# A change to a kernel

A Trainium2 kernel in raw Bass. Each change is traced through the code before it is run; then its result is given, and at the end why.

## The inputs

From the reference program:

~~~python
kernel_name = 'mk_gnn_preln_d1_gnn_r32_4738a3'
~~~

The reference program's inputs, by name, type and shape:

~~~text
x: float32 [3125, 128]
src: int32 [103125]
dst: int32 [103125]
L0_gnn_W_in: float32 [128, 256]
L0_gnn_b_in: float32 [256]
L0_gnn_router_W: float32 [3, 512, 8]
L0_gnn_router_b: float32 [3, 8]
L0_gnn_weak_W: float32 [3, 4, 256, 256]
L0_gnn_weak_b: float32 [3, 4, 256]
L0_gnn_strong_W1: float32 [3, 4, 256, 512]
L0_gnn_strong_b1: float32 [3, 4, 512]
L0_gnn_strong_W2: float32 [3, 4, 512, 256]
L0_gnn_strong_b2: float32 [3, 4, 256]
L0_gnn_conf_W: float32 [3, 256, 1]
L0_gnn_conf_b: float32 [3, 1]
L0_gnn_W_out: float32 [256, 128]
L0_gnn_b_out: float32 [128]
~~~

## The kernel

This version passes the check below. Parts that the changes do not touch are left out, as marked.

~~~python
import concourse.bass as bass
from concourse import mybir
from contextlib import ExitStack
F32 = mybir.dt.float32
F32R = mybir.dt.float32r
BF16 = mybir.dt.bfloat16
F16 = mybir.dt.float16
I32 = mybir.dt.int32
U32 = mybir.dt.uint32
ACT = mybir.ActivationFunctionType
ALU = mybir.AluOpType
AX = mybir.AxisListType
P = 128
EPS = 1e-5
def gnn_program(nc, x, edges, dst, w_in, b_in, route_w, route_b, pieces, weak_b, b1, b2, w_out, b_out, out):
    N, IN = x.shape
    E = edges.shape[0]
    LAYERS, _, KR, NE1 = route_w.shape
    NE = NE1 - 1
    NWEAK = weak_b.shape[1]
    NSTRONG = NE - NWEAK
    WQ = pieces.shape[1]
    KH = KR // 2
    H = KH * P
    KF = b1.shape[2] // NSTRONG
    OUT = w_out.shape[2]
    NB = (N + P - 1) // P
    LROWS = N - (NB - 1) * P
    WIN = 16
    CH = 5
    PCH = 2
    CAP = CH * P
    GROUPS = (N + WIN - 1) // WIN
    GP = P // WIN
    GBODY = 2 * GP
    SLOTS = GBODY * CH
    MW = NB * WIN
# ... lines 38 to 49 stand in the diff
    starts_dram = nc.dram_tensor("starts_scratch", (2 * P,), I32)
    at_upper_dram = nc.dram_tensor("at_upper_scratch", (NB, P, NB * P), BF16)
    slot_x = nc.dram_tensor("slot_inputs", (XROWS, H), F32)
    slot_y = nc.dram_tensor("slot_results", (YROWS, H), F32)
    with ExitStack() as ctx:
        def sb(name, shape, dt, c=ctx):
            return c.enter_context(nc.sbuf_tensor(name, list(shape), dt))
        def sem(name):
            return ctx.enter_context(nc.semaphore(name))
        h_hi = sb("h_hi", [P, NB, H], F32R)
        h_lo = sb("h_lo", [P, NB, H], F32R)
        h_logits = sb("h_logits", [P, NB, NE1], F32)
        rdeg = sb("rdeg", [P, NB], F32)
        route_sb = sb("route_sb", [P, LAYERS, KR, NE1], F32)
        route_b_sb = sb("route_b_sb", [1, LAYERS, NE1], F32)
# ... lines 65 to 69 left out
        region_0 = sb("region_0", [P, NE], F32)
# ... lines 71 to 73 left out
        bank = [ctx.enter_context(nc.psum_tensor(f"bank{i}", [P, 512], F32)) for i in range(8)]
        held = sem("held")
        def hold(eng, s, value):
            eng.wait_ge(s, value)
            eng.sem_inc(held, 1)
# ... lines 79 to 84 left out
        def parts_of_block(dve, b, u):
# ... lines 86 to 88 left out
            nc.vector.tensor_tensor(lo, h_new[:, u], hi, ALU.subtract).then_inc(parts_done, 1)
        def keep_block(act, n, b, u, logits=True):
# ... lines 91 to 94 left out
            if logits:
                hold(act, hl_done, n + 3)
                nc.scalar.activation(h_logits[:, bass.ds(b, 1)].rearrange("p o e -> p (o e)"),
                                     bank[4 + u][:, 0:NE1], ACT.Copy).then_inc(hl_kept, 1)
# ... lines 99 to 114 left out
        with ExitStack() as c1:
# ... lines 116 to 143 left out
            ed = sb1("ed", [P, 2, SLOTS, 2], I32)
# ... lines 145 to 148 left out
            col = sb1("col", [P, SLOTS], F32)
# ... lines 150 to 168 left out
            y_ready = sem("y_ready")
# ... lines 170 to 179 left out
            ed_in = [sem("ed_in0"), sem("ed_in1")]
            keys_ready = sem("keys_ready")
# ... lines 182 to 188 left out
            piece_free = sem("piece_free")
# ... lines 190 to 194 left out
            BODIES = TRIPS
            @block.sync
            def _(sp):
                sp.dma_start(x_all[:, 0:NB - 1], x[0:(NB - 1) * P, :].rearrange("(b p) f -> p b f", p=P)).then_inc(x_in, 16)
                sp.wait_ge(s_zero, 1)
                sp.dma_start(x_all[0:LROWS, NB - 1], x[(NB - 1) * P:N, :]).then_inc(x_in, 16)
# ... lines 201 to 204 left out
                sp.dma_start(b_in_sb[:], b_in.rearrange("(o f) -> o f", o=1).to_broadcast([P, H])).then_inc(s_wait, 16)
# ... lines 206 to 214 left out
                def fetch(b, par, count):
                    hold(sp, keys_ready, b + 1)
                    with sp.Fori(0, count) as g:
                        first = sp.value_load(start_row[0:1, bass.ds(b * GBODY + g, 1)], min_val=0, max_val=E - CAP)
                        sp.dma_start(ed[:, par, bass.ds(g * CH, CH), :],
                                     edges[bass.ds(first, CAP), :].rearrange("(p k) two -> p k two", k=CH)
                                     ).then_inc(ed_in[par], 16)
                def store(k, slot, uses):
                    hold(sp, rdeg_ready, k + 3)
                    sp.dma_start(at_dram[bass.ds(k, 1)].rearrange("o p c -> p (o c)"),
                                 piece[:, slot].rearrange("p s d -> p (s d)")).then_inc(at_stored[slot], 16)
# ... lines 226 to 239 stand in the diff
                    if par == 0:
                        sp.wait_ge(ed_in[0], 16 * GBODY * (BODIES // 2))
                        fetch(BODIES, 0, LASTG)
                store(NB - 1, 0, BODIES + 1)
            @block.gpsimd
            def _(pool):
# ... lines 246 to 265 left out
                nc.gpsimd.affine_select(out=identf[:], in_=identf[:], compare_op=ALU.not_equal, fill=1.0,
                                        base=0, pattern=[[-1, P]], channel_multiplier=1)
                nc.gpsimd.affine_select(out=before_b[:], in_=before_b[:], compare_op=ALU.is_gt, fill=0.0,
                                        base=0, pattern=[[1, P]], channel_multiplier=-1)
                pool.drain().then_inc(s_const, 1)
                pool.wait_ge(idx_ready, 1)
                for k in range(2):
                    nc.gpsimd.indirect_dma_start(
                        out=rows_i[:, k, :], out_offset=None, in_=dst.rearrange("(p k) -> p k", p=ROWS),
                        in_offset=bass.IndirectOffsetOnAxis(ap=row_idx[:, k:k + 1], axis=0),
                        bounds_check=ROWS - 1, oob_is_err=False).then_inc(rows_in[k], 16)
# ... lines 277 to 292 left out
            def _(act):
                act.sem_inc(win_evac, 4)
                act.sem_inc(hT_ready, 2)
                act.sem_inc(hl_kept, 2)
                act.sem_inc(h0_ready, 2)
                act.wait_ge(s_const, 1)
                act.wait_ge(var_ready, 1)
                nc.scalar.activation(std[:], mv[:, :, 1], ACT.Sqrt, bias=epsc[:, 0:1]).then_inc(std_ready, 1)
                def relu(b):
                    act.wait_ge(yT_done, b + 1)
                    act.wait_ge(proj_done, b + 1)
                    nc.scalar.activation(h0[:, b % 2], bank[b % 2][:, 0:P], ACT.Relu).then_inc(h0_ready, 1)
# ... lines 305 to 309 left out
                def evacuate(n, gi, slot):
                    act.wait_ge(win_done, n + 5)
                    nc.scalar.activation(piece[:, slot, :, (gi % GP) * WIN:(gi % GP + 1) * WIN],
                                         bank[gi % 4][:, 0:MW].rearrange("p (s d) -> p s d", d=WIN),
                                         ACT.Copy).then_inc(win_evac, 1)
# ... lines 315 to 327 stand in the diff
                act.wait_ge(s_cleared, 4 * BODIES * 16)
            @block.vector
            def _(dve):
                dve.sem_inc(keys_ready, 2)
                dve.sem_inc(rdeg_ready, 2)
# ... lines 333 to 347 left out
                nc.vector.tensor_scalar(row_idx[:], full_rows[:], float(ROWS - 1), None, ALU.min).then_inc(idx_ready, 1)
# ... lines 349 to 351 left out
                for b in range(NB):
                    nc.vector.tensor_scalar(x_all[:, b, :], x_all[:, b, :], mv[:, b, 0:1], rstd[:, b:b + 1],
                                            ALU.subtract, ALU.mult).then_inc(y_ready, 1)
# ... lines 355 to 363 left out
                nc.vector.tensor_scalar(start_i[:], start_f[:], float(E - CAP), None, ALU.min).then_inc(start_ready, 1)
# ... lines 365 to 372 left out
                def keys(b, par, n):
# ... lines 374 to 386 left out
                    dve.drain().then_inc(keys_ready, 1)
# ... lines 388 to 402 left out
                def reciprocal_degree(k, slot):
# ... lines 404 to 406 left out
                    nc.vector.reciprocal(rdeg[:, bass.ds(k, 1)], rdeg[:, bass.ds(k, 1)]).then_inc(rdeg_ready, 1)
                with dve.Fori(0, BODIES // 2) as i:
                    for par in range(2):
                        dve.wait_ge(ed_in[par], 16 * GBODY * (i + 1))
# ... lines 411 to 416 left out
                dve.wait_ge(ed_in[0], 16 * (GBODY * (BODIES // 2) + LASTG))
# ... lines 418 to 426 left out
            def _(pe):
                pe.sem_inc(win_done, 4)
                pe.sem_inc(proj_done, 2)
                pe.sem_inc(hT_done, 2)
                pe.sem_inc(hl_done, 2)
                pe.sem_inc(deg_done, 2)
# ... lines 433 to 438 left out
                def transpose_x(b):
                    pe.wait_ge(y_ready, b + 1)
# ... lines 441 to 486 left out
        with ExitStack() as cg:
# ... lines 488 to 522 left out
            def _(sp):
# ... lines 524 to 526 left out
                with sp.Else():
                    sp.dma_start(g_ed[:], edges.rearrange("(p k) two -> p k two", p=ROWS)).then_inc(g_in, 16)
                    sp.sem_inc(g_free, 1)
                    with sp.Fori(0, NB) as b:
# ... lines 531 to 536 left out
                        sp.sem_inc(g_free, 1)
# ... lines 538 to 551 left out
            def _(dve):
# ... lines 553 to 555 left out
                with dve.Else():
                    dve.sem_inc(g_taken, 1)
                    dve.wait_ge(g_const, 1)
                    dve.wait_ge(g_in, 16)
                    src, to = g_ed[:, :, 0], g_ed[:, :, 1]
# ... lines 561 to 601 left out
            def _(pe):
# ... lines 603 to 605 left out
                with pe.Else():
                    pe.sem_inc(g_mult, 1)
# ... lines 608 to 614 left out
                    with pe.Fori(0, NB) as b:
                        hold(pe, g_taken, b + 1)
                        edge_of_block(True)
                        with pe.Fori(0, NCH) as c:
# ... lines 619 to 621 left out
                                nc.tensor.matmul(bank[j][:, 0:w], g_hot_s[:], g_hot_m[:, 512 * j:512 * j + w],
                                                 start=False, stop=False, skip_group_check=True)
                            nc.tensor.matmul(bank[BANKS][:, 0:1], g_hot_d[:], onesb[0:ROWS, 0:1], start=False, stop=False,
# ... lines 625 to 635 stand in the diff
        GFIRST, GOTHER = (NB - 1) // GOT + 1, (NB - 1) // GOT
        FIRST, SECOND = TRIPS + 1, TRIPS
        SC = 5
        assert NB % SC == 0
        def join(eng, n):
            eng.drain().then_inc(phase_end, 1)
# ... lines 642 to 653 stand in the diff
                for v in range(GOT):
                    collect(pool, y_got, l, GOT * i + v, v)
            collect(pool, y_got, l, NB - 1, 0, LROWS)
        def combine(dve, y_got, l, b, v, i, rows=P):
            n = NB * (l + 1) + b
            R = slice(0, rows)
            hold(dve, got[v], 32 * ((GOTHER if v else GFIRST) * l + i + 1))
            hold(dve, hT_done, n + 1)
            for k, part in enumerate((h_hi, h_lo)):
                nc.vector.scalar_tensor_tensor(y_got[R, v, k], y_got[R, v, k], g_all[R, bass.ds(b, 1), k],
                                               part[R, bass.ds(b, 1)].rearrange("p o f -> p (o f)"), ALU.mult, ALU.add)
            dve.drain()
            nc.vector.tensor_tensor(h_new[R, v % 2], y_got[R, v, 0], y_got[R, v, 1], ALU.add).then_inc(new_ready, 1)
        def in_pairs(eng, step):
            with eng.Fori(0, TRIPS) as i:
                for u in range(2):
                    step(2 * i + u, u, i)
            step(NB - 1, 0, TRIPS)
        with ExitStack() as c2:
            def sb2(name, shape, dt):
                return sb(name, shape, dt, c2)
# ... lines 675 to 687 stand in the diff
            stage = stage_f[:].rearrange("p (u f) -> p u f", u=2)
            x_rows = stage_f[:, 0:2 * H].rearrange("p (s f) -> p s f", s=2)
            v = stage_f[:, 2 * H:2 * H + 2 * TOK].rearrange("p (u n) -> p u n", u=2)
            w_hi = sb2("w_hi", [P, WQ, 512], F32R)
            w_lo = sb2("w_lo", [P, WQ, 512], F32R)
            bias = sb2("bias", [P, NE, H], F32)
            b1_sb = sb2("b1_sb", [P, NSTRONG * KF], F32)
            lg = sb2("lg", [P, NE1], F32)
            top = sb2("top", [P, 8], F32)
            idx = sb2("idx", [P, 8], U32)
# ... lines 698 to 709 left out
            slot_now = sb2("slot_now", [P, 2, 2], U32)
# ... lines 711 to 713 left out
            shift = sb2("shift", [P, NE], F32)
            taken = sb2("taken", [P, NE], F32)
            taken_i = sb2("taken_i", [P, NE], I32)
# ... lines 717 to 720 left out
            plan = sb2("plan", [1, 4 * NE], I32)
            zeroed = sem("zeroed")
# ... lines 723 to 731 left out
            agg_ready = sem("agg_ready")
            agg_free = sem("agg_free")
# ... lines 734 to 746 left out
            xl_ready = sem("xl_ready")
            unit_done = sem("unit_done")
            hi_ready = sem("hi_ready")
# ... lines 750 to 774 stand in the diff
                    join(eng, 3 * l + 1)
                    phase_b(l, False)
                    join(eng, 3 * l + 2)
                    phase_c(l)
                    join(eng, 3 * l + 3)
                phase_a(LAYERS - 1)
                join(eng, 3 * LAYERS - 2)
                phase_b(LAYERS - 1, True)
            assert TRIPS - 1 == 1 + WQ // 2
            def blocks_of_a(eng, step):
                step(0, 0, 0, None, 0)
                step(0, 1, 1, None, 1)
                with eng.Fori(1, TRIPS - 1) as i:
                    step(i, 2 * i, 0, 2 * i - 2, None)
                    step(i, 2 * i + 1, 1, 2 * i - 1, None)
                step(TRIPS - 1, NB - 3, 0, None, None)
                step(TRIPS - 1, NB - 2, 1, None, None)
                step(TRIPS, NB - 1, 0, None, NB - 1)
            def uses(l, b_turn, u):
                return (SECOND if u else FIRST) * l + b_turn
            @block.sync
            def _(sp):
# ... lines 797 to 813 left out
                def phase_a(l):
# ... lines 815 to 818 left out
                    def fast(i, b, u, q, end):
                        if end not in (0, 1):
                            load(b, u, uses(l, i, u))
# ... lines 822 to 833 left out
                def phase_b(l, last):
                    def rows(X, first):
                        hold(sp, xT_done, X + 1)
                        sp.dma_start(x_rows[:], slot_x[bass.ds(first, TOK), :].rearrange("(s p) f -> p s f", p=P)
# ... lines 838 to 854 stand in the diff
                    nc.gpsimd.dma_start(bias[:, NWEAK:NE, :], b2[bass.ds(l, 1)].to_broadcast([P, NSTRONG, H])
                                        ).then_inc(small_in, 16)
                    nc.gpsimd.dma_start(b1_sb[:], b1[bass.ds(l, 1)].rearrange("o p u -> p (o u)")).then_inc(small_in, 16)
                    def scatter(b, u, uses, rows=P):
                        n = NB * l + b
                        hold(pool, slot_ready, n + 1)
# ... lines 861 to 867 stand in the diff
                    with pool.Fori(0, TRIPS) as i:
# ... lines 869 to 875 stand in the diff
                act.sem_inc(aT_ready, 2)
# ... lines 877 to 887 stand in the diff
                        nc.scalar.activation(w_hi[:, bass.ds(q, 1)].rearrange("p o f -> p (o f)"), stage[:, u],
                                             ACT.Copy).then_inc(w_hi_done, 1)
                    def convert(m, u, use, upper=False):
                        hold(act, at_in[u], 16 * (use + 1))
                        hold(act, pass_done, m + 1)
                        at = at_in_sb[:, u].rearrange("p s d -> p (s d)")
                        if upper:
                            at = at.bitcast(BF16)
                        for c in range(NB // SC):
                            cols = slice(c * SC * P, (c + 1) * SC * P)
                            last = nc.scalar.activation(at_r[:, u].rearrange("p s d -> p (s d)")[:, cols], at[:, cols],
                                                        ACT.Copy)
                            last.then_inc(at_ready, 1)
                        act.drain().then_inc(at_used[u], 1)
                    def transposed(b, u):
                        hold(act, aT_done, NB * l + b + 1)
                        nc.scalar.activation(aT[:, u].rearrange("p k n -> p (k n)"), bank[2 + u][:, 0:H], ACT.Copy
# ... lines 905 to 917 left out
                    def general(i, b, u, q, end):
                        n = NB * l + b
                        convert(2 * n, 0, n)
                        convert(2 * n + 1, 1, n, upper=True)
# ... lines 922 to 926 left out
                    with act.If(slow == 0):
                        convert(NB * l, 0, uses(l, 0, 0))
                        blocks_of_a(act, fast)
                    with act.Else():
                        blocks_of_a(act, general)
                    act.nop()
# ... lines 933 to 963 stand in the diff
            @block.vector
            def _(dve):
                dve.sem_inc(combined, GOT)
                dve.sem_inc(w_split, 2)
                dve.sem_inc(agg_ready, 2)
                dve.sem_inc(lg_taken, 1)
                dve.sem_inc(lo_ready, 2)
                dve.sem_inc(y_ready, 2)
                dve.wait_ge(zeroed, 1)
                def phase_a(l):
                    nc.vector.tensor_copy(next_slot[:], region_0[:])
                    dve.drain()
                    def weights(u, q):
                        hold(dve, w_hi_done, WQ * l + q + 1)
                        at = bass.ds(q, 1)
                        nc.vector.tensor_tensor(w_lo[:, at].rearrange("p o f -> p (o f)"), stage[:, u],
                                                w_hi[:, at].rearrange("p o f -> p (o f)"), ALU.subtract).then_inc(w_split, 1)
                    def mean(b, u):
# ... lines 982 to 988 stand in the diff
                        dve.wait_ge(lg_done, n + 1)
                        nc.vector.tensor_tensor(lg[:], bank[4][:, 0:NE1],
                                                h_logits[:, bass.ds(b, 1)].rearrange("p o e -> p (o e)"), ALU.add
# ... lines 992 to 994 left out
                        nc.vector.tensor_scalar(dz[:, 1:2], lg[:, NE:NE1], -1.0, None, ALU.mult)
                        dve.drain()
                        nc.vector.max_index(idx[:], top[:], lg[:, 0:NE])
                        nc.vector.tensor_tensor(dz[:, 0:1], top[:, 1:2], top[:, 0:1], ALU.subtract)
# ... lines 999 to 1008 left out
                        nc.vector.tensor_tensor(member[R], hots[R, 0], hots[R, 1], ALU.add).then_inc(member_ready, 1)
                    def place(b, u):
                        n = NB * l + b
                        hold(dve, ex_ready, n + 1)
                        nc.vector.tensor_scalar(den[:], ex[:], 1.0, None, ALU.add)
# ... lines 1014 to 1016 left out
                        nc.vector.tensor_tensor(gt[:, 0:1], rec[:, 0:1], rec[:, 1:2], ALU.mult)
                        hold(dve, rank_done, n + 1)
                        nc.vector.tensor_tensor(pos[:], bank[5][:, 0:NE], next_slot[:], ALU.add)
                        dve.drain()
                        nc.vector.tensor_tensor(gt[:, 1:2], gt[:, 0:1], ex[:, 0:1], ALU.mult)
                        nc.vector.tensor_tensor(prod[:], hots[:], pos[:].unsqueeze(1).to_broadcast([P, 2, NE]), ALU.mult)
                        nc.vector.tensor_tensor(next_slot[:], bank[5][:, NE:2 * NE], next_slot[:], ALU.add)
                        dve.drain()
# ... lines 1025 to 1030 stand in the diff
                    def step(i, b, u, q, end):
                        mean(b, u)
                        if q is not None:
                            weights(u, q)
                        if end != 0:
                            place(b - 1, 1 - u)
                        choose(b, end == NB - 1)
                    blocks_of_a(dve, step)
# ... lines 1039 to 1047 stand in the diff
                    nc.vector.tensor_copy(sums[0][:, NE:2 * NE], plan_f[:, 0:NE])
                    dve.drain()
                    for k, step_ in enumerate((1, 2, 4)):
                        a, b = sums[k % 2], sums[(k + 1) % 2]
                        nc.vector.tensor_tensor(b[:, NE:2 * NE], a[:, NE:2 * NE], a[:, NE - step_:2 * NE - step_], ALU.add)
                        dve.drain()
                    s = sums[1]
                    nc.vector.tensor_scalar(plan_f[:, NE:2 * NE], s[:, NE - 1:2 * NE - 1], tiles_before[:, 0:1], None, ALU.add)
# ... lines 1056 to 1062 stand in the diff
                    nc.vector.tensor_tensor(tiles_before[:], tiles_before[:], s[:, 2 * NE - 1:2 * NE], ALU.add)
                    dve.drain()
                    nc.vector.tensor_copy(plan[:], plan_f[0:1, :])
# ... lines 1066 to 1068 left out
                    nc.vector.tensor_tensor(moved[:], moved[:], shift[:].unsqueeze(1).to_broadcast([P, 2 * NB, NE]), ALU.mult)
                    dve.drain()
                    nc.vector.tensor_reduce(idx_all[:], moved[:], AX.X, ALU.add)
# ... lines 1072 to 1101 stand in the diff
                        combine(dve, y_got, l, b, v, i, rows)
                        dve.drain().then_inc(combined, 1)
                        parts_of_block(dve, b, v % 2)
                    with dve.Fori(0, (NB - 1) // GOT) as i:
                        for v in range(GOT):
                            step(GOT * i + v, v, i)
                    step(NB - 1, 0, (NB - 1) // GOT, LROWS)
                layers(phase_a, phase_b, phase_c, dve)
            @block.tensor
            def _(pe):
                slow = pe.value_load(slow_flag[0:1, 0:1], min_val=0, max_val=1)
                pe.sem_inc(pass_done, 2)
                pe.sem_inc(xT_done, 1)
                def phase_a(l):
# ... lines 1116 to 1137 left out
                    def aggregate(i, b, u, end, both):
# ... lines 1139 to 1156 left out
                        pe.sem_inc(agg_done, 1)
# ... lines 1158 to 1161 left out
                    pe.nop()
                    ranks(NB - 2)
                    transpose_mean(NB - 1, 0)
# ... lines 1165 to 1186 stand in the diff
                                last.then_inc(y_done, 1)
                            return
# ... lines 1189 to 1201 stand in the diff
                                if s == 0:
                                    hold(pe, lo_ready, KF * S + f + 3)
                                q = NWEAK + KH * NSTRONG + (e - NWEAK) * (KF // 2) + f // 2
                                cols = slice((f % 2) * H, (f % 2 + 1) * H)
                                for j, (a, w) in enumerate(((act_hi, w_hi), (act_lo, w_hi), (act_hi, w_lo))):
                                    last = nc.tensor.matmul(bank[3 + s][:, 0:H], a[:, f, s * P:(s + 1) * P],
# ... lines 1208 to 1214 stand in the diff
                        n = NB * (l + 1) + b
                        transpose_block(pe, n, u)
                        logits_of_block(pe, n, u, l + 1)
                    in_pairs(pe, step)
                layers(phase_a, phase_b, phase_c, pe)
        with ExitStack() as c3:
            L = LAYERS - 1
            x_all = sb("x_out", [P, NB, OUT], F32, c3)
            y_got = sb("y_got", [P, GOT, 2, H], F32, c3)
            w_out_sb = sb("w_out_sb", [P, KH, OUT], F32, c3)
# ... lines 1225 to 1233 left out
            def _(sp):
                sp.dma_start(x_all[:, 0:NB - 1], x[0:(NB - 1) * P, :].rearrange("(b p) f -> p b f", p=P)).then_inc(o_in, 16)
                sp.dma_start(x_all[0:LROWS, NB - 1], x[(NB - 1) * P:N, :]).then_inc(o_in, 16)
# ... lines 1237 to 1243 left out
                sp.dma_start(out[(NB - 1) * P:N, :], x_all[0:LROWS, NB - 1]).then_inc(o_stored, 16)
# ... lines 1245 to 1258 left out
            def _(dve):
                dve.sem_inc(o_ready, 2)
# ... lines 1261 to 1265 left out
                def finish(b, u, rows=P):
                    hold(dve, o_done, b + 1)
                    at = x_all[0:rows, bass.ds(b, 1)].rearrange("p o f -> p (o f)")
                    nc.vector.tensor_tensor(at, at, bank[4 + u][0:rows, 0:OUT], ALU.add).then_inc(o_ready, 1)
# ... lines 1270 to 1296 left out
def kernel(**inputs):
# ... lines 1298 to 1301 left out
    L, NS, H, F = a["strong_W1"].shape
    NW = a["weak_W"].shape[1]
    NE = NW + NS
# ... lines 1305 to 1308 left out
    first = a["strong_W1"].reshape(L, NS * 2, P, F)
# ... lines 1310 to 1332 left out
~~~

## The check

Each version is built for the chip and then run in the instruction-level simulator with its race detector on. The run must end, and the outputs must be finite and agree with the reference within bounds. A version can fail by a data race, a semaphore race, a deadlock, NaN or inf, wrong values, a read of memory that it has not written, or a refusal by the build. The simulator fills memory that was never written with NaN and refuses most reads of bytes that still belong to an earlier tile.

## Change 1, to the kernel above

~~~diff
--- before.py
+++ after.py
@@ -38,12 +38,13 @@
     ROWS = 125
     ROWLEN = E // ROWS
     TOK = 2 * P
-    REGION = -(-N // TOK) * TOK
+    PAIR = 2 * TOK
+    REGION = -(-N // PAIR) * PAIR
     TRIPS = (NB - 1) // 2
     XR = -(-(NE * REGION + TOK) // (2 * TRIPS * P))
     XROWS = XR * 2 * TRIPS * P
-    LTILES = 2 * N // TOK + NE
-    YR = -(-(LTILES + 1) * TOK // (2 * TRIPS * P))
+    LPAIRS = (2 * N + NE * (PAIR - 1)) // PAIR
+    YR = -(-(LPAIRS * PAIR + TOK) // (2 * TRIPS * P))
     YROWS = YR * 2 * TRIPS * P
     assert ROWS * ROWLEN == E and NB % 2 == 1 and KH == 2 and WQ <= 2 * TRIPS and WQ % 2 == 0
     at_dram = nc.dram_tensor("at_scratch", (NB, P, NB * P), F16)
@@ -226,14 +227,14 @@
                     hold(sp, at_stored[slot], 16 * uses)
                     sp.sem_inc(piece_free, 1)
                 sp.sem_inc(piece_free, 2)
-                fetch(0, 0, GBODY)
-                fetch(1, 1, GBODY)
+                fetch(0, 0, GBODY // 2)
+                fetch(1, 1, GBODY // 2)
                 with sp.Fori(0, BODIES // 2 - 1) as i:
                     for par in range(2):
                         store(4 * i + 2 * par, 0, 2 * i + par + 1)
                         store(4 * i + 2 * par + 1, 1, 2 * i + par + 1)
                         hold(sp, ed_in[par], 16 * GBODY * (i + 1))
-                        fetch(2 * i + 2 + par, par, GBODY)
+                        fetch(2 * i + 2 + par, par, GBODY // 2)
                 for par in range(2):
                     store(NB - 5 + 2 * par, 0, BODIES - 1 + par)
                     store(NB - 4 + 2 * par, 1, BODIES - 1 + par)
@@ -315,13 +316,31 @@
                 def clear(slots, per, k):
                     act.dma_start(slots[bass.ds(k * per * P, per * P), :].rearrange("(p r) f -> p r f", p=P),
                                   zero[:].unsqueeze(1).to_broadcast([P, per, H])).then_inc(s_cleared, 16)
-                with act.Fori(0, BODIES) as i:
+                def fetch(b, par, g):
+                    first = act.value_load(start_row[0:1, bass.ds(b * GBODY + g, 1)], min_val=0, max_val=E - CAP)
+                    act.dma_start(ed[:, par, g * CH:(g + 1) * CH, :],
+                                  edges[bass.ds(first, CAP), :].rearrange("(p k) two -> p k two", k=CH)
+                                  ).then_inc(ed_in[par], 16)
+                act.wait_ge(start_in, 16)
+                for par in range(2):
+                    for g in range(GBODY // 2, GBODY):
+                        fetch(par, par, g)
+                def turn(b, par, more):
+                    if more:
+                        hold(act, keys_ready, b + 3)
                     for k in range(2):
-                        clear(slot_x, XR, 2 * i + k)
-                        clear(slot_y, YR, 2 * i + k)
-                        act.wait_ge(piece_free, 2 * i + k + 1)
+                        clear(slot_x, XR, 2 * b + k)
+                        clear(slot_y, YR, 2 * b + k)
+                        act.wait_ge(piece_free, 2 * b + k + 1)
                         for gi in range(GP):
-                            evacuate((2 * i + k) * GP + gi, gi, k)
+                            if more and gi % 2:
+                                fetch(b + 2, par, GBODY // 2 + (k * GP + gi) // 2)
+                            evacuate((2 * b + k) * GP + gi, gi, k)
+                with act.Fori(0, BODIES // 2 - 1) as i:
+                    for par in range(2):
+                        turn(2 * i + par, par, True)
+                for par in range(2):
+                    turn(BODIES - 2 + par, par, False)
                 act.wait_ge(piece_free, NB)
                 for gi in range(LASTG):
                     evacuate(2 * BODIES * GP + gi, gi, 0)
@@ -625,11 +644,12 @@
                                              skip_group_check=True).then_inc(g_mult, 1)
                         edge_of_block(False).then_inc(g_sum, 1)
                 pe.nop()
+        slot_here = sem("slot_here")
         combined = sem("combined")
         phase_end = sem("phase_end")
         g_all = sb("g_all", [P, NB, 2], F32)
         slots_all = sb("slots_all", [P, 2 * NB], U32)
-        slot_get = sb("slot_get", [P, 2, 2], U32)
+        slot_get = sb("slot_get", [P, 4, 2], U32)
         GOT = 4
         assert (NB - 1) % GOT == 0
         got = [sem(f"got{i}") for i in range(GOT)]
@@ -642,12 +662,12 @@
             hold(eng, phase_end, 5 * n)
         def collect(pool, y_got, l, b, v, rows=P):
             hold(pool, combined, NB * l + b + 1)
-            nc.gpsimd.tensor_copy(slot_get[:, v % 2], slots_all[:, bass.ds(2 * b, 2)])
-            pool.drain()
+            nc.gpsimd.tensor_copy(slot_get[:, v], slots_all[:, bass.ds(2 * b, 2)]).then_inc(slot_here, 1)
+            hold(pool, slot_here, NB * l + b + 1)
             for k in range(2):
                 nc.gpsimd.indirect_dma_start(
                     out=y_got[0:rows, v, k], out_offset=None, in_=slot_y[:],
-                    in_offset=bass.IndirectOffsetOnAxis(ap=slot_get[0:rows, v % 2, k:k + 1], axis=0),
+                    in_offset=bass.IndirectOffsetOnAxis(ap=slot_get[0:rows, v, k:k + 1], axis=0),
                     bounds_check=YROWS - 1, oob_is_err=False).then_inc(got[v], 16)
         def collect_all(pool, y_got, l):
             with pool.Fori(0, (NB - 1) // GOT) as i:
@@ -675,13 +695,15 @@
             at_in_sb = sb2("at_in_sb", [P, 2, NB, P], F16)
             shared = sb2("shared", [P, 2 * NB * P], F32R)
             at_r = shared[:].rearrange("p (u s d) -> p u s d", u=2, d=P)
-            x_hi = shared[:, 0:KH * TOK].rearrange("p (k n) -> p k n", k=KH)
-            x_lo = shared[:, KH * TOK:2 * KH * TOK].rearrange("p (k n) -> p k n", k=KH)
-            act_hi = shared[:, 2 * KH * TOK:2 * KH * TOK + KF * TOK].rearrange("p (k n) -> p k n", k=KF)
-            act_lo = shared[:, (2 * KH + KF) * TOK:(2 * KH + KF) * TOK + KF * TOK].rearrange("p (k n) -> p k n", k=KF)
+            parts = shared[:, 0:4 * KH * TOK].rearrange("p (u h k n) -> p u h k n", u=2, h=2, k=KH)
+            x_hi, x_lo = parts[:, :, 0], parts[:, :, 1]
+            acts = shared[:, 4 * KH * TOK:4 * KH * TOK + 2 * KF * TOK].rearrange("p (h k n) -> p h k n", h=2, k=KF)
+            act_hi, act_lo = acts[:, 0], acts[:, 1]
             pool_f = sb2("phase_buffer", [P, 8 * H], F32)
             agg = pool_f[:, 0:2 * H].rearrange("p (u f) -> p u f", u=2)
             aT = pool_f[:, 2 * H:4 * H].rearrange("p (u k n) -> p u k n", u=2, k=KH)
+            AGG = 4
+            agg_out = pool_f[:, 4 * H:8 * H].rearrange("p (u f) -> p u f", u=AGG)
             y_sb = pool_f[:, 4 * H:8 * H].rearrange("p (u s f) -> p u s f", u=2, s=2)
             y_got = pool_f[:].rearrange("p (u k f) -> p u k f", u=GOT, k=2)
             stage_f = sb2("stage", [P, 2 * 512], F32)
@@ -750,25 +772,27 @@
             lo_ready = sem("lo_ready")
             y_done = sem("y_done")
             y_ready = sem("y_ready2")
-            y_out = sem("y_out")
+            y_out = [sem("y_out0"), sem("y_out1")]
+            x_bank = (0, 7)
             unit_bank = (1, 2, 5, 6)
             block = c2.enter_context(nc.Block())
             def each_expert(eng, tile, last=None):
-                def planned(k, e):
-                    return eng.value_load(plan[0:1, k * NE + e:k * NE + e + 1], min_val=0, max_val=LAYERS * LTILES)
+                def planned(k, e, most):
+                    return eng.value_load(plan[0:1, k * NE + e:k * NE + e + 1], min_val=0, max_val=most)
                 for e in range(NE):
-                    count = eng.value_load(plan[0:1, e:e + 1], min_val=1, max_val=REGION // TOK)
-                    base = planned(1, e)
-                    sbase = planned(2, e) if e >= NWEAK else 0
-                    lbase = eng.value_load(plan[0:1, 3 * NE + e:3 * NE + e + 1], min_val=0, max_val=LTILES - 1)
+                    count = eng.value_load(plan[0:1, e:e + 1], min_val=1, max_val=REGION // PAIR)
+                    base = planned(1, e, LAYERS * LPAIRS)
+                    sbase = planned(2, e, LAYERS * LPAIRS) if e >= NWEAK else 0
+                    lbase = planned(3, e, LPAIRS - 1)
                     with eng.Fori(0, count) as t:
-                        Y = nc.s_assert_within(lbase + t, 0, LTILES - 1, skip_runtime_bounds_check_because=
-                                               "the layer's tiles are at most LTILES")
-                        tile(e, t, base + t, sbase + t, Y)
+                        Y = nc.s_assert_within(lbase + t, 0, LPAIRS - 1, skip_runtime_bounds_check_because=
+                                               "the layer's pairs are at most LPAIRS")
+                        for p in range(2):
+                            tile(e, t, p, 2 * (base + t) + p, 2 * (sbase + t) + p, base + t, Y)
                 if last is not None:
                     last(base + count)
             def first_tile(eng):
-                return eng.value_load(plan[0:1, NE:NE + 1], min_val=0, max_val=LAYERS * LTILES)
+                return 2 * eng.value_load(plan[0:1, NE:NE + 1], min_val=0, max_val=LAYERS * LPAIRS)
             def layers(phase_a, phase_b, phase_c, eng):
                 with eng.Fori(0, LAYERS - 1) as l:
                     phase_a(l)
@@ -838,17 +862,21 @@
                                      ).then_inc(x_in2, 16)
                     if not last:
                         load_first(l + 1)
-                    each_expert(sp, lambda e, t, G, S, Y: rows(G + l, t * TOK + REGION * e),
-                                lambda G: rows(G + l, XROWS - TOK))
+                    each_expert(sp, lambda e, t, p, G, S, pair, Y: rows(G + l, t * PAIR + (REGION * e + p * TOK)),
+                                lambda pairs: rows(2 * pairs + l, XROWS - TOK))
                 load_first(0)
                 layers(phase_a, phase_b, lambda l: None, sp)
             @block.gpsimd
             def _(pool):
-                pool.sem_inc(agg_free, 2)
+                pool.sem_inc(agg_free, AGG)
                 nc.gpsimd.memset(pool_f[:], 0.0)
                 for t in (sums[0], sums[1], tiles_before, strong_shift, plan_f):
                     nc.gpsimd.memset(t[:], 0.0)
                 pool.drain().then_inc(zeroed, 1)
+                for p in range(2):
+                    nc.gpsimd.dma_start(slot_y[YROWS - (2 - p) * P:YROWS - (1 - p) * P, :], y_sb[:, p, 0]
+                                        ).then_inc(y_out[p], 16)
+                    pool.wait_ge(y_out[p], 16)
                 def phase_a(l):
                     nc.gpsimd.dma_start(bias[:, 0:NWEAK, :], weak_b[bass.ds(l, 1)].to_broadcast([P, NWEAK, H])
                                         ).then_inc(small_in, 16)
@@ -861,7 +889,7 @@
                         for k in range(2):
                             nc.gpsimd.indirect_dma_start(
                                 out=slot_x[:], out_offset=bass.IndirectOffsetOnAxis(ap=slot_now[0:rows, u, k:k + 1], axis=0),
-                                in_=agg[0:rows, u], in_offset=None, bounds_check=XROWS - 1, oob_is_err=False
+                                in_=agg_out[0:rows, bass.ds(b % AGG, 1)].rearrange("p o f -> p (o f)"), in_offset=None, bounds_check=XROWS - 1, oob_is_err=False
                                 ).then_inc(scattered, 16)
                         hold(pool, scattered, 32 * (n + 1))
                         pool.sem_inc(agg_free, 1)
@@ -869,7 +897,16 @@
                         for u in range(2):
                             scatter(2 * i + u, u, i)
                     scatter(NB - 1, 0, TRIPS, LROWS)
-                layers(phase_a, lambda l, last: None, lambda l: collect_all(pool, y_got, l), pool)
+                def phase_b(l, last):
+                    def store(e, t, p, G, S, pair, Y):
+                        hold(pool, y_ready, 2 * G + 4)
+                        nc.gpsimd.dma_start(slot_y[bass.ds(Y * PAIR + p * TOK, TOK), :].rearrange("(s p) f -> p s f", p=P),
+                                            y_sb[:, p]).then_inc(y_out[p], 16)
+                    def stored(pairs):
+                        for p in range(2):
+                            hold(pool, y_out[p], 16 * (pairs + 1))
+                    each_expert(pool, store, stored)
+                layers(phase_a, phase_b, lambda l: collect_all(pool, y_got, l), pool)
             @block.scalar
             def _(act):
                 slow = act.value_load(slow_flag[0:1, 0:1], min_val=0, max_val=1)
@@ -877,11 +914,6 @@
                 act.sem_inc(hi_ready, KF)
                 for u in range(2):
                     act.sem_inc(at_used[u], 1)
-                act.wait_ge(zeroed, 1)
-                for u in range(2):
-                    act.dma_start(slot_y[YROWS - TOK:YROWS, :].rearrange("(s p) f -> p s f", p=P), y_sb[:, u]
-                                  ).then_inc(y_out, 16)
-                    act.wait_ge(y_out, 16 * (u + 1))
                 def phase_a(l):
                     def weights(i, u, q):
                         hold(act, w_in_[u], 16 * (WQ // 2 * l + i))
@@ -933,31 +965,26 @@
                     transposed(NB - 1, 0)
                     exponentials(NB - 1)
                 def phase_b(l, last):
-                    def upper(X):
+                    def upper(X, p):
                         act.wait_ge(xT_done, X + 2)
-                        nc.scalar.activation(x_hi[:].rearrange("p k n -> p (k n)"), bank[0][:], ACT.Copy
+                        nc.scalar.activation(x_hi[:, p].rearrange("p k n -> p (k n)"), bank[x_bank[p]][:], ACT.Copy
                                              ).then_inc(xh_ready, 1)
-                    def tile(e, t, G, S, Y):
-                        X = G + l
+                    def tile(e, t, p, G, S, pair, Y):
                         if e < NWEAK:
-                            hold(act, y_done, 2 * G + 2)
-                        else:
-                            for f in range(KF):
-                                hold(act, unit_done, KF * S + f + 1)
-                                act.wait_ge(lo_ready, KF * S + f + 1)
-                                src = bank[unit_bank[f]][:, 0:TOK]
-                                col = (e - NWEAK) * KF + f
-                                nc.scalar.activation(v[:, f % 2], src, ACT.Relu, bias=b1_sb[:, col:col + 1])
-                                nc.scalar.activation(act_hi[:, f], src, ACT.Relu, bias=b1_sb[:, col:col + 1])
-                                act.drain().then_inc(hi_ready, 1)
-                        upper(X + 1)
-                        hold(act, y_ready, 2 * G + 4)
-                        hold(act, y_out, 16 * (G + 2))
-                        act.dma_start(slot_y[bass.ds(Y * TOK, TOK), :].rearrange("(s p) f -> p s f", p=P),
-                                      y_sb[:, bass.ds(G % 2, 1)].rearrange("p o s f -> p (o s) f")).then_inc(y_out, 16)
+                            upper(G + l + 1, 1 - p)
+                            return
+                        for f in range(KF):
+                            hold(act, unit_done, KF * S + f + 1)
+                            act.wait_ge(lo_ready, KF * S + f + 1)
+                            src = bank[unit_bank[f]][:, 0:TOK]
+                            col = (e - NWEAK) * KF + f
+                            nc.scalar.activation(v[:, f % 2], src, ACT.Relu, bias=b1_sb[:, col:col + 1])
+                            nc.scalar.activation(act_hi[:, f], src, ACT.Relu, bias=b1_sb[:, col:col + 1]
+                                                 ).then_inc(hi_ready, 1)
+                        upper(G + l + 1, 1 - p)
                     hold(act, small_in, 48 * (l + 1))
-                    upper(first_tile(act) + l)
-                    each_expert(act, tile, lambda G: hold(act, y_out, 16 * (G + 2)))
+                    upper(first_tile(act) + l, 0)
+                    each_expert(act, tile)
                 def phase_c(l):
                     in_pairs(act, lambda b, u, uses: keep_block(act, NB * (l + 1) + b, b, u))
                 layers(phase_a, phase_b, phase_c, act)
@@ -982,7 +1009,9 @@
                         n = NB * l + b
                         hold(dve, agg_done, n + 1)
                         hold(dve, agg_free, n + 1)
-                        nc.vector.tensor_scalar(agg[:, u], bank[u][:, 0:H], rdeg[:, bass.ds(b, 1)], None, ALU.mult
+                        nc.vector.tensor_scalar(agg[:, u], bank[u][:, 0:H], rdeg[:, bass.ds(b, 1)], None, ALU.mult)
+                        nc.vector.tensor_scalar(agg_out[:, bass.ds(b % AGG, 1)].rearrange("p o f -> p (o f)"),
+                                                bank[u][:, 0:H], rdeg[:, bass.ds(b, 1)], None, ALU.mult
                                                 ).then_inc(agg_ready, 1)
                     def choose(b, last=False):
                         n = NB * l + b
@@ -1025,6 +1054,7 @@
                         nc.vector.tensor_reduce(slot_f[:], prod[:], AX.X, ALU.add)
                         nc.vector.tensor_copy(g_all[:, bass.ds(b, 1)].rearrange("p o k -> p (o k)"), gt[:])
                         dve.drain()
+                        hold(dve, agg_free, n + AGG - 1)
                         nc.vector.tensor_copy(slot_now[:, u], slot_f[:])
                         nc.vector.tensor_copy(slots_f[:, bass.ds(2 * b, 2)], slot_f[:])
                         dve.drain().then_inc(slot_ready, 1)
@@ -1039,9 +1069,9 @@
                     place(NB - 1, 0)
                     nc.vector.tensor_tensor(taken[:], next_slot[:], region_0[:], ALU.subtract)
                     dve.drain()
-                    nc.vector.tensor_scalar(taken_i[:], taken[:], float(TOK - 1), None, ALU.add)
-                    dve.drain()
-                    nc.vector.tensor_scalar(taken_i[:], taken_i[:], TOK.bit_length() - 1, None, ALU.logical_shift_right)
+                    nc.vector.tensor_scalar(taken_i[:], taken[:], float(PAIR - 1), None, ALU.add)
+                    dve.drain()
+                    nc.vector.tensor_scalar(taken_i[:], taken_i[:], PAIR.bit_length() - 1, None, ALU.logical_shift_right)
                     dve.drain()
                     nc.vector.tensor_scalar(plan_f[:, 0:NE], taken_i[:], 1.0, None, ALU.max)
                     dve.drain()
@@ -1056,7 +1086,7 @@
                     nc.vector.tensor_tensor(strong_shift[:], strong_shift[:], s[:, NE + NWEAK - 1:NE + NWEAK], ALU.add)
                     dve.drain()
                     nc.vector.tensor_copy(plan_f[:, 3 * NE:4 * NE], s[:, NE - 1:2 * NE - 1])
-                    nc.vector.scalar_tensor_tensor(shift[:], s[:, NE - 1:2 * NE - 1], float(TOK), region_0[:],
+                    nc.vector.scalar_tensor_tensor(shift[:], s[:, NE - 1:2 * NE - 1], float(PAIR), region_0[:],
                                                    ALU.mult, ALU.subtract)
                     nc.vector.tensor_scalar(plan_f[:, 2 * NE + NWEAK:3 * NE], plan_f[:, NE + NWEAK:2 * NE],
                                             strong_shift[:, 0:1], None, ALU.subtract)
@@ -1072,30 +1102,30 @@
                     dve.drain()
                     nc.vector.tensor_tensor(slots_all[:], slots_f[:], idx_all[:], ALU.add)
                 def phase_b(l, last):
-                    def lower(X):
+                    def lower(X, p):
                         hold(dve, xh_ready, X + 1)
-                        nc.vector.tensor_tensor(x_lo[:].rearrange("p k n -> p (k n)"), bank[0][:],
-                                                x_hi[:].rearrange("p k n -> p (k n)"), ALU.subtract).then_inc(xl_ready, 1)
-                    def results(e, G):
-                        hold(dve, y_out, 16 * (G + 1))
+                        nc.vector.tensor_tensor(x_lo[:, p].rearrange("p k n -> p (k n)"), bank[x_bank[p]][:],
+                                                x_hi[:, p].rearrange("p k n -> p (k n)"), ALU.subtract
+                                                ).then_inc(xl_ready, 1)
+                    def results(e, G, p, pair):
+                        hold(dve, y_out[p], 16 * (pair + 1))
                         for s in range(2):
-                            y = y_sb[:, bass.ds(G % 2, 1), s].rearrange("p o f -> p (o f)")
                             hold(dve, y_done, 2 * G + s + 1)
-                            i = nc.vector.tensor_tensor(y, bank[3 + s][:, 0:H], bias[:, e], ALU.add)
+                            i = nc.vector.tensor_tensor(y_sb[:, p, s], bank[3 + s][:, 0:H], bias[:, e], ALU.add)
                             if e < NWEAK:
                                 dve.drain()
-                                i = nc.vector.tensor_scalar(y, y, 0.0, None, ALU.max)
+                                i = nc.vector.tensor_scalar(y_sb[:, p, s], y_sb[:, p, s], 0.0, None, ALU.max)
                             i.then_inc(y_ready, 1)
-                    def tile(e, t, G, S, Y):
+                    def tile(e, t, p, G, S, pair, Y):
                         if e >= NWEAK:
                             for f in range(KF):
                                 hold(dve, hi_ready, KF * S + f + KF + 1)
                                 nc.vector.tensor_tensor(act_lo[:, f], v[:, f % 2], act_hi[:, f], ALU.subtract
                                                         ).then_inc(lo_ready, 1)
-                        lower(G + l + 1)
-                        results(e, G)
+                        lower(G + l + 1, 1 - p)
+                        results(e, G, p, pair)
                     hold(dve, small_in, 48 * (l + 1))
-                    lower(first_tile(dve) + l)
+                    lower(first_tile(dve) + l, 0)
                     each_expert(dve, tile)
                 def phase_c(l):
                     def step(b, v, i, rows=P):
@@ -1165,22 +1195,22 @@
                     logits(NB - 1, 0)
                     ranks(NB - 1)
                 def phase_b(l, last):
-                    def transposes(X):
+                    def transposes(X, p):
                         hold(pe, x_in2, 16 * (X + 1))
                         for k in range(KH):
                             for s in range(2):
-                                last = nc.tensor.transpose(bank[0][:, k * TOK + s * P:k * TOK + (s + 1) * P],
+                                last = nc.tensor.transpose(bank[x_bank[p]][:, k * TOK + s * P:k * TOK + (s + 1) * P],
                                                            x_rows[:, s, k * P:(k + 1) * P], identf[:])
                         last.then_inc(xT_done, 1)
-                    def tile(e, t, G, S, Y):
+                    def tile(e, t, p, G, S, pair, Y):
                         X = G + l
                         pe.wait_ge(xl_ready, X + 1)
                         if e < NWEAK:
-                            transposes(X + 1)
+                            transposes(X + 1, 1 - p)
                             for s in range(2):
                                 hold(pe, y_ready, 2 * G + s + 1)
                                 terms = [(a, w, k) for k in range(KH)
-                                         for a, w in ((x_hi, w_hi), (x_hi, w_lo), (x_lo, w_hi))]
+                                         for a, w in ((x_hi[:, p], w_hi), (x_hi[:, p], w_lo), (x_lo[:, p], w_hi))]
                                 for j, (a, w, k) in enumerate(terms):
                                     last = nc.tensor.matmul(bank[3 + s][:, 0:H], a[:, k, s * P:(s + 1) * P],
                                                             w[:, e, k * H:(k + 1) * H], start=(j == 0), stop=(j == 5))
@@ -1189,13 +1219,13 @@
                         for f in range(KF):
                             hold(pe, hi_ready, KF * S + f + 1)
                             terms = [(w, a, k) for k in range(KH)
-                                     for w, a in ((w_hi, x_hi), (w_hi, x_lo), (w_lo, x_hi))]
+                                     for w, a in ((w_hi, x_hi[:, p]), (w_hi, x_lo[:, p]), (w_lo, x_hi[:, p]))]
                             for j, (w, a, k) in enumerate(terms):
                                 last = nc.tensor.matmul(bank[unit_bank[f]][:, 0:TOK],
                                                         w[:, NWEAK + KH * (e - NWEAK) + k, f * P:(f + 1) * P],
                                                         a[:, k, :], start=(j == 0), stop=(j == 5))
                             last.then_inc(unit_done, 1)
-                        transposes(X + 1)
+                        transposes(X + 1, 1 - p)
                         for s in range(2):
                             hold(pe, y_ready, 2 * G + s + 1)
                             for f in range(KF):
@@ -1208,7 +1238,7 @@
                                                             w[:, q, cols], start=(f + j == 0),
                                                             stop=(f == KF - 1 and j == 2))
                             last.then_inc(y_done, 1)
-                    transposes(first_tile(pe) + l)
+                    transposes(first_tile(pe) + l, 0)
                     each_expert(pe, tile)
                 def phase_c(l):
                     def step(b, u, uses):
~~~

### Trace

1. Hunks, in order.
 - Sizes: `PAIR = 512`; `REGION`, `LPAIRS` and `YR` are recomputed.
 - SP fetches `GBODY // 2` groups per body. ACT fetches the rest through a new `fetch` and `turn`, using `start_in`, `keys_ready` and `ed_in`.
 - New semaphore `slot_here`; `slot_get` grows to 4 slots; `collect` loses its drain.
 - `shared` is re-cut into `parts` and `acts`. `agg_out` (4 slots) is placed on `pool_f[:, 4H:8H]`, where `y_sb` also lies.
 - `y_out` becomes two semaphores; `x_bank = (0, 7)`; `each_expert` works in pairs.
 - SP's rows follow the pairs. Pool takes the initial `slot_y` stores, the result stores and `agg_free` of 4; scatters read `agg_out`.
 - ACT loses the initial stores, the `y_done` hold, the result stores and the drain before `hi_ready`.
 - DVE `mean` writes twice, `place` gains a hold, the plan uses PAIR, and `lower`/`results` take `p`.
 - PE takes `p`.

2. Sizes. `NB % 5 == 0`, `(NB - 1) % 4 == 0` and `TRIPS - 1 == 1 + WQ // 2` allow NB = 25 with WQ = 20. With KH = 2, and KF = 4 from `unit_bank`, `parts` needs 4*2*256 = 2048 columns and `acts` 2*4*256 = 2048. Together that is 4096, against 2*25*128 = 6400. It fits.

3. Split fetch. GP = 8 and GBODY = 16. SP takes groups 0..7. In ACT's turn, gi = 1,3,5,7 with k = 0 gives 8+0..8+3, and k = 1 gives (8+1)//2 = 4 up to 7, so 12..15. Each body gets 16 DMAs, and `16 * GBODY * (i + 1)` is right.
 Can ACT overwrite keys still being read? It holds `keys_ready, b + 3`. The semaphore starts at 2, so keys(b) has finished. Those keys followed DVE's full `ed_in` wait, so second-round increments cannot stand in for first-round ones.
 Trip 0 fetches bodies 2 and 3. The last looped pair fetches BODIES-2 and BODIES-1, and the last two turns fetch none. The definition and count of `start_in` are left out.
 Could ACT's hold deadlock? Body b+2 needs turn b, and turn b needs keys(b), earlier stores and, for its evacuations, `win_done` of its own windows. No cycle shows in the printed lines.

4. `collect`. The copy increments `slot_here` and pool holds NB*l+b+1, which is one copy per block. This covers the cross-core matter on GpSimd too. Within a layer slot v is reused four blocks later. `combined` starts at 4, so block b needs the combine of b-4, which waited on `got[v]`. The earlier gather has used its offsets by then.

5. Pair bookkeeping. For l = 0, pair 0, p = 0: X = 0, operands in half 0, next transposes X = 1 in bank 7. For p = 1: X = 1, next X = 2 in bank 0. The layer ends with the dummy X = 2*pairs + l in bank 0, and the next layer starts at 2*pairs + l + 1, again with p = 0. The counts stay contiguous.
 Is `x_hi[:, 1-p]` free when `upper(X+1)` writes? It waits `xT_done, X + 2`, so PE has issued and completed transposes X+1, after tile X-1's matmuls. PE completes matmuls in order. Bank 1-p was read by `lower(X-1)`, and PE passed `xl_ready, X` for tile X-1.

6. The removed drain before `hi_ready`. `v` is written by the ACTIVATE before the one that increments. ScalarE is a strict FIFO by the Trainium skill's PSUM page, so the second ACTIVATE's completion plausibly covers `v`. The skill does not spell out write completion between two such instructions. `agg` ahead of `agg_out` has the same shape. This is a mild doubt.

7. `y_out[p]`. The initial store gives 16. `results` for pair 0 holds 16; pair 1 holds 32, which needs pair 0's store. `stored(pairs)` holds 16*(pairs+1). Stores hold `y_ready, 2 * G + 4`, initial 2, so both halves are done. Consistent.

8. `agg` reuse. `agg_free` now starts at 4, so it no longer protects the two-slot `agg`. Can mean(2) overwrite agg[0] under PE's transpose? DVE's choose(0) waits `lg_done` before then, and logits of block 0 follow its transposed mean. Closed.
 `agg_out` slot b%4: mean(4) holds agg_free ≥ 5, so scatter 0 is complete. `slot_now[u]`: `agg_free, n + AGG - 1` at n = 2 is 5, so scatter 0 is complete. Right.

9. `agg_out` against the first stores. With `y_sb` viewed as (u s f), `y_sb[:, 0, 0]` is `pool_f[4H:5H]`, which is `agg_out[:, 0]`. `y_sb[:, 1, 0]` is `[6H:7H]`, which is `agg_out[:, 2]`. Pool's order is: `sem_inc(agg_free, AGG)`, memsets, `drain().then_inc(zeroed, 1)`, then the two DMAs that read those bytes, each awaited by pool alone.
 DVE waits `zeroed, 1` and enters phase_a. mean(0) holds `agg_done, 1` and `agg_free, 1`, the latter already 4. It then writes `agg_out[:, 0]`. Does anything after pool's `y_out` wait lead there?

10. Candidates. `agg_done` comes from PE, fed by ACT's `at_ready`. ACT formerly waited `zeroed` and `y_out` before converting, and the diff deletes both. Pool's later increments in `phase_a`, apart from `held`, are `small_in` (shown held in phase_b), `scattered` and `agg_free` beyond 4, and the latter pair needs `slot_ready` from place(0), which runs after mean(0). No phase join precedes layer 0. So no printed line orders the DMA read of `[4H:5H]` before DVE's write.
 mean(2) holds agg_free ≥ 3, and place(0) and place(1) hold 3 and 4, all met by the initial 4. So `[6H:7H]` is unordered as well. Parts of SP's and PE's phase_a are left out, yet `y_out` is now a list and cannot be an old wait there.

11. Timing. Loading a block, converting it and multiplying probably takes longer than the first store, so values would likely stay right. The ordering is nevertheless absent. Later layers are separated by joins and `stored`.

12. Weighing. Fetch split, pairs, banks and collect close. The remaining doubts are the dropped drain and the hidden `start_in`. The strongest finding is steps 9 and 10: pool's start-up DMA reads of `y_sb` race with DVE's first writes to `agg_out`. A race detector is expected to report it early in layer 0. A pass is possible if the detector looks only at overlap in time, or if a left-out line orders the two.

Verdict before the run: it fails with a data race (chance of passing: 32 in 100).

### Result

The version failed with a data race.

~~~text
RaceCondition: Single-core race (core 0)
WRITE(phase_buffer) without proper synchronization with prior op READ(phase_buffer) that updates y_out0 to 16, but this WRITE only waited on y_out0 >= 0. The prior op is SDMA packets on SWDGE queue 0 (qPoolDynamic) engines 0,1,2,3,4,5,6,7,8,9,10,11,12,13,14,15 (#2 on engine 0).
Prior Instruction I-5085 :  PL DMACopy out=[dt.float32@slot_results_set+3080192:[[256, 128], [1, 256]]] in=[dt.float32@phase_buffer_set+1024:[[2048, 128], [1, 256]]] queue=qPoolDynamic mode=Copy oob_is_err=True cce_op=AluOpType.bypass single_packet=False ant_dge_precooked=False  update:S[y_out0]+=16
Current Instruction I-9040 : DVE TensorScalarPtr out=[dt.float32@phase_buffer_set+1024:[[2048, 128], [1, 256]]] in=[dt.float32@bank0_set:[[512, 128], [1, 256]], dt.float32@rdeg_set:[[25, 128], [1, 1]]] op0=AluOpType.mult reverse0=False op1=AluOpType.bypass reverse1=False apply_transpose=False is_tensor_scalar_addr=False is_scalar_tensor_tensor=False is_tensor_tensor_scan=False negate_second_output=False  update:S[agg_ready]++1
~~~

## Trying a fix

Steps 9 and 10 found this fault. Prior Instruction I-5085 is Pool's start-up store of `y_sb[:, 0, 0]`, at byte 1024. Current Instruction I-9040 is DVE's write of `agg_out` slot 0 there. DVE waited only for `zeroed`, hence y_out0 >= 0, not 16.

~~~diff
--- before.py
+++ after.py
@@ -873,9 +873,10 @@
                 for t in (sums[0], sums[1], tiles_before, strong_shift, plan_f):
                     nc.gpsimd.memset(t[:], 0.0)
-                pool.drain().then_inc(zeroed, 1)
+                pool.drain()
                 for p in range(2):
                     nc.gpsimd.dma_start(slot_y[YROWS - (2 - p) * P:YROWS - (1 - p) * P, :], y_sb[:, p, 0]
                                         ).then_inc(y_out[p], 16)
                     pool.wait_ge(y_out[p], 16)
+                pool.drain().then_inc(zeroed, 1)
                 def phase_a(l):
                     nc.gpsimd.dma_start(bias[:, 0:NWEAK, :], weak_b[bass.ds(l, 1)].to_broadcast([P, NWEAK, H])
~~~

The first drain still puts the memsets before both stores. `zeroed` now rises only after Pool has waited for 16 on each `y_out`, so DVE's wait covers the reads of slots 0 and 2. The count stays 1, and the stores need nothing from DVE, so no cycle appears. The remaining risk is a hidden later fault, such as the dropped drain before `hi_ready` or the pair bookkeeping; a pass is favoured. Chance of passing: 79 in 100.

The patched version stopped with an error in the simulator.

~~~text
ValueError: Unsupported input/output APs
~~~

### A second try, on top of the first

The race no longer shows; the new error names no instruction. The race stopped the first run at DVE's first `agg_out` write; Pool's `scatter` comes later. That scatter is likely what now stops: the change made the `in_` of its indirect DMA an address computed from the loop, `bass.ds(b % AGG, 1)`. Before, it was the fixed `agg[0:rows, u]`, and `collect` likewise keeps both tile and offsets fixed, copying them to `slot_get` first. A repair can name the slot at build time and keep four slots. Unrolling Pool's loop by `AGG` does so: `b = AGG * i + u` gives slot `u`, while `slot_now` has two slots, so `u % 2`. `(NB - 1) % GOT == 0` with GOT = AGG = 4 makes the trips whole; block NB - 1 takes slot 0.

~~~diff
--- before.py
+++ after.py
@@ -890,12 +890,12 @@
                         for k in range(2):
                             nc.gpsimd.indirect_dma_start(
-                                out=slot_x[:], out_offset=bass.IndirectOffsetOnAxis(ap=slot_now[0:rows, u, k:k + 1], axis=0),
-                                in_=agg_out[0:rows, bass.ds(b % AGG, 1)].rearrange("p o f -> p (o f)"), in_offset=None, bounds_check=XROWS - 1, oob_is_err=False
+                                out=slot_x[:], out_offset=bass.IndirectOffsetOnAxis(ap=slot_now[0:rows, u % 2, k:k + 1], axis=0),
+                                in_=agg_out[0:rows, u], in_offset=None, bounds_check=XROWS - 1, oob_is_err=False
                                 ).then_inc(scattered, 16)
                         hold(pool, scattered, 32 * (n + 1))
                         pool.sem_inc(agg_free, 1)
-                    with pool.Fori(0, TRIPS) as i:
-                        for u in range(2):
-                            scatter(2 * i + u, u, i)
+                    with pool.Fori(0, (NB - 1) // AGG) as i:
+                        for u in range(AGG):
+                            scatter(AGG * i + u, u, i)
                     scatter(NB - 1, 0, TRIPS, LROWS)
                 def phase_b(l, last):
~~~

Each scatter now has the fixed source form that passed before the change. The slots agree with DVE's `b % AGG`, every block is scattered once, and the holds and increments per block are unchanged, so no count moves. The error names no line, so another access could be meant, and later parts such as the pair bookkeeping and the drain dropped before `hi_ready` have still not run. A pass is somewhat more likely than not. Chance of passing: 73 in 100.

The patched version passed the check.

The run confirms both repairs together on the simulator; no chip ran the patched version. The race is cured. Two facts in the first cause need correcting: "at byte 1024" is element 1024, byte 4096, and "waited only for `zeroed`" omits `agg_done` and `agg_free`. The pass supports the reading of `scatter`, whose error named no instruction. The last patch also took away the `rearrange` of that source, so the two were not tested apart.

## Why change 1 failed

The rule for the race comes from the Trainium skill's DMA page: a DMA has finished only at its full completion count. A compute write to the bytes that it reads must be ordered after that, for instance by a wait of its own engine or by a later signal of an engine that waited. In the kernel before the change `agg` lay in `[0:2H]`, clear of `y_sb`, and ACT waited for both stores before converting.

The order is therefore missing on a chip too. Whether DVE would ever arrive before the read was not run.

The runs bear out a second fault, which the race hid. The simulator did not take the indirect DMA of `scatter` with its source written as `bass.ds(b % AGG, 1)` and rearranged, though it took DVE's write in that form. The likely reason is the slot computed from the loop variable; with the slot fixed at build time and no `rearrange` the run passed. This is a refusal by the simulator, and the runs say nothing of a chip here.

The trace in hindsight. Steps 9 and 10 decided the first failure. Step 9's "each awaited by pool alone" is too broad, since DVE's `results` also holds `y_out[p]`, but that comes in `phase_b`, after the racing write. The slot 2 overlap of step 10 follows from the code, is not named by the message, and is cured by the same move.

The trace missed the second fault. Step 1 notes that "scatters read `agg_out`", and step 8 checks the slot numbers, but no step asks whether an indirect DMA may take its source from a slot computed in the loop.

Step 5 is false where it says of `upper(X+1)` "It waits `xT_done, X + 2`": that call waits for X + 3, which with the initial 1 covers transposes X+1. Its conclusion stands.

Step 6's drain doubt remains in the patched version; the simulator accepts it, and the chip stays unsettled. Step 3's `start_in`, step 8's logits order and step 10's PE chain rested partly on left-out lines. Step 11's timing is a guess.

To carry over. When a new buffer is laid over bytes that a start-up DMA reads, check that the new writer's engine waits for something signalled after that DMA's full completion count, and list which waits the same change removed from other engines. When a ring of slots grows beyond the unroll of its loop, check whether an indirect DMA now takes its source from a slot computed in the loop; naming the slot at build time is the form that passed here.
